# A change to a kernel

A Trainium2 kernel in raw Bass. Each change is traced through the code before it is run; then its result is given, and at the end why.

## The inputs

The reference program's inputs, by name, type and shape:

~~~text
x: float32 [32, 32, 512]
itok_B_0_23: int32 [32]
itok_B_0_2: int32 [32]
L0_cond_W: float32 [512, 512]
L0_cond_b: float32 [512]
L0_cond_lora_As: float32 [32, 512, 16]
L0_cond_lora_Bs: float32 [32, 16, 512]
L0_attn_Wq: float32 [512, 512]
L0_attn_Wk: float32 [512, 128]
L0_attn_Wv: float32 [512, 128]
L0_attn_Wo: float32 [512, 512]
L0_attn_cos: float32 [512, 16]
L0_attn_sin: float32 [512, 16]
L0_cond2_W: float32 [512, 512]
L0_cond2_lora_A: float32 [5, 512, 32]
L0_cond2_lora_B_w: float32 [512, 32]
L0_ffn_router_w: float32 [4, 512]
L0_ffn_A: float32 [4, 16, 512]
L0_ffn_B: float32 [4, 512, 16]
~~~

## The kernel

This version passes the check below. Parts that the changes do not touch are left out, as marked.

~~~python
from contextlib import ExitStack
import numpy as np
import concourse.bass as bass
from concourse import mybir
F32 = mybir.dt.float32
F32R = mybir.dt.float32r
I32 = mybir.dt.int32
ALU = mybir.AluOpType
ACT = mybir.ActivationFunctionType
AX = mybir.AxisListType
P = 128
B, T, D = 32, 32, 512
KT = D // P
G = 4
SEQ = B // G
TOK = SEQ * T
TT = TOK // P
HD, NG, PH = 16, 8, 4
R1, R2 = 16, 32
SLOTS, LABELS = 32, 5
E, R = 4, 16
EW = E * R + E
PAIRS = SEQ // 2
NEG = -3.0e38
ACT_SLOTS = 2
C_ID, C_ROT, C_CAUSAL, C_KG, C_SLOT, C_LABEL, C_VG, C_TRI, C_N = 0, 128, 256, 288, 296, 304, 308, 324, 340
# ... lines 27 to 43 left out
def program(nc, x, slot_ids, label_ids, cW, cb, lA, lB, wq, wk, wv, wo, cos, sin, w2, a2, bw, rw, fA, fB, consts, out):
    ctx = ExitStack()
    with ctx:
        def sb(name, shape, dt=F32):
            return ctx.enter_context(nc.sbuf_tensor(name, shape, dt))
        def sem(name):
            return ctx.enter_context(nc.semaphore(name))
        K = sb("K", [P, C_N])
# ... lines 52 to 54 left out
        WT = [sb(f"WT{i}", [P, KT, D], F32R) for i in "hl"]
# ... lines 56 to 65 left out
        RA = sb("RA", [EW, D])
        RAT = sb("RAT", [P, KT, EW])
        RT = sb("RT", [P, KT, EW])
# ... lines 69 to 71 left out
        BT = sb("BT", [E * R, D])
# ... lines 73 to 75 left out
        CS = sb("CS", [P, 2, T])
# ... lines 77 to 97 left out
        PT = sb("PT", [P, 2, 2, 2, P])
        cT = [sb(f"cT{i}", [P, PH, SEQ, T], F32R) for i in "hl"]
        xres = sb("xres", [P, TT, D])
        x1 = sb("x1", [P, TT, D])
# ... lines 102 to 105 left out
        mid = sb("mid", [P, TT, EW])
        m1 = sb("m1", [P, TT])
        lm = sb("lm", [P, TT, E])
        gt = sb("gt", [P, TT, E, E])
        eq = sb("eq", [P, TT, E, E])
        rk = sb("rk", [P, TT, E])
        le = sb("le", [P, TT, E])
        gw = sb("gw", [P, TT, E])
        gs = sb("gs", [P, TT])
        gr = sb("gr", [P, TT])
        gate = sb("gate", [P, TT, E])
        mg = sb("mg", [P, TT, P])
        mgT = sb("mgT", [E * R, TT, P])
        bank = [ctx.enter_context(nc.psum_tensor(f"bank{i}", [P, 512], F32)) for i in range(8)]
        FR, SMALL, SC, PTB, CTX, OUT = bank[0:2], bank[2], bank[3:5], bank[5], bank[6], bank[7]
        TB = [OUT, PTB]
        d_ids, d_K, d_cs, d_W, d_b, d_q, d_k, d_v, d_o, d_w2, d_bw, d_ra, d_bf = map(
            sem, "d_ids d_K d_cs d_W d_b d_q d_k d_v d_o d_w2 d_bw d_ra d_bf".split())
        d_x, d_slot, d_xres, d_a2, d_out = map(sem, "d_x d_slot d_xres d_a2 d_out".split())
# ... lines 125 to 131 left out
        rotk_ps, rotq_ps, k_sin, q_sin, k_cos, q_cos, k_rope, q_rope, kbd_sb, vr_ps, vbd_sb = map(
            sem, "rotk_ps rotq_ps k_sin q_sin k_cos q_cos k_rope q_rope kbd_sb vr_ps vbd_sb".split())
        sc_ps, masked, maxed, shifted, exped, summed, recip, normed, pt_ps, pt_sb, ctx_ps, ctx_sb = map(
            sem, "sc_ps masked maxed shifted exped summed recip normed pt_ps pt_sb ctx_ps ctx_sb".split())
        wo_ps, x1_sb, x1T_ps, x1T_sb, low_ps, low_sb, mid_ps, mid_sb = map(
            sem, "wo_ps x1_sb x1T_ps x1T_sb low_ps low_sb mid_ps mid_sb".split())
        g_step, g_exp, g_mid, mgT_ps, mgT_sb, dl_ps, fin_sb = map(
            sem, "g_step g_exp g_mid mgT_ps mgT_sb dl_ps fin_sb".split())
        ident = K[:, C_ID:C_ID + P]
        rot = K[:, C_ROT:C_ROT + P]
        xg = x.rearrange("(g t p) s d -> g p t (s d)", g=G, p=4) if False else x
        def load_slots(eng, g, seqs=range(SEQ)):
            for s in seqs:
                slot = eng.value_load(ids[0:1, 0, bass.ds(g * SEQ + s, 1)], min_val=0, max_val=SLOTS - 1)
# ... lines 146 to 151 left out
        def _(sp):
            xf = x.rearrange("(g t s) u d -> g t (s u) d", g=G, t=TT)
            of = out.rearrange("(g t s) u d -> g t (s u) d", g=G, t=TT)
            def load_x(g):
                for t in range(TT):
                    sp.dma_start(xin[:, t, :], xf[bass.ds(g, 1), t].rearrange("a p d -> p (a d)")).then_inc(d_x, 16)
            def load_labels(g):
                for s in range(SEQ):
                    label = sp.value_load(ids[0:1, 1, bass.ds(g * SEQ + s, 1)], min_val=0, max_val=LABELS - 1)
                    sp.dma_start(A2n[:, s].rearrange("p k r -> p (k r)"),
                                 a2[bass.ds(label, 1)].rearrange("a (p k) r -> p (a k r)", k=KT)).then_inc(d_a2, 16)
            def load_xres(g):
                for t in range(TT):
                    sp.dma_start(xres[:, t, :], xf[bass.ds(g, 1), t].rearrange("a p d -> p (a d)")).then_inc(d_xres, 16)
            def front_loads(g):
                sp.wait_ge(xT_ps, 2 * g)
                load_x(g)
                sp.wait_ge(A1_l, g)
                sp.wait_ge(y_ps, 2 * g)
                load_slots(sp, g)
            def back_loads(g):
                sp.wait_ge(x1_sb, TT * g)
                load_xres(g)
                sp.wait_ge(a2_laid, g)
                load_labels(g)
            def store(g):
                sp.wait_ge(fin_sb, TT * (g + 1))
                for t in range(TT):
                    sp.dma_start(of[bass.ds(g, 1), t].rearrange("a p d -> p (a d)"), x1[:, t, :]).then_inc(d_out, 16)
            sp.dma_start(ids[:, 0], slot_ids.rearrange("(a b) -> a b", a=1)).then_inc(d_ids, 16)
            sp.dma_start(ids[:, 1], label_ids.rearrange("(a b) -> a b", a=1)).then_inc(d_ids, 16)
            load_x(0)
            sp.dma_start(bias[:], cb.rearrange("(c p) -> p c", p=P), allow_slow_non_contiguous=True).then_inc(d_b, 16)
            sp.wait_ge(d_ids, 32)
            load_slots(sp, 0, range(ACT_SLOTS, SEQ))
# ... lines 187 to 190 left out
            sp.dma_start(RA[0:E * R], fA.rearrange("e r d -> (e r) d")).then_inc(d_ra, 16)
            sp.dma_start(RA[E * R:EW], rw).then_inc(d_ra, 16)
            sp.wait_ge(WT_l, KT)
            sp.dma_start(W2[:], w2.rearrange("(c p) i -> p c i", p=P)).then_inc(d_w2, 16)
# ... lines 195 to 203 left out
            with sp.Fori(0, G - 2) as g:
                front_loads(g + 2)
                back_loads(g + 1)
                store(g)
            back_loads(G - 1)
            store(G - 2)
            store(G - 1)
            sp.wait_ge(d_out, 16 * TT * G)
        @block.scalar
        def _(act):
            act.dma_start(K[:], consts).then_inc(d_K, 16)
            for c in range(KT):
                act.dma_start(Wn[:, c], cW[P * c:P * (c + 1)]).then_inc(d_W, 16)
            act.dma_start(Wqn[:], wq.rearrange("(c p) n -> p c n", p=P)).then_inc(d_q, 16)
            act.wait_ge(d_ids, 32)
            load_slots(act, 0, range(ACT_SLOTS))
            def copy(dst, src):
                return nc.scalar.copy(dst, src)
            def lay_adapters(g):
                act.wait_ge(d_slot, 16 * 2 * SEQ * (g + 1))
                if not (isinstance(g, int) and g == 0):
                    act.wait_ge(h_ps, g)
                copy(A1[0][:].rearrange("p k s r -> p s k r"), A1n[:]).then_inc(a1_laid, 1)
            def lay_labels(g):
                act.wait_ge(d_a2, 16 * SEQ * (g + 1))
                if not (isinstance(g, int) and g == 0):
                    act.wait_ge(low_ps, TT * g)
                copy(A2[:].rearrange("p k s r -> p s k r"), A2n[:]).then_inc(a2_laid, 1)
            def x_cols(g):
                for h in range(2):
                    act.wait_ge(xT_ps, 2 * g + h + 1)
                    copy(xT[0][:, 2 * h:2 * h + 2].rearrange("p k t -> p (k t)"), FR[h][:]).then_inc(xT_sb, 1)
            def y_cols(g, h):
                act.wait_ge(y_ps, 2 * g + h + 1)
                for c in (2 * h, 2 * h + 1):
                    nc.scalar.activation(yT[:, c, :], FR[h][:, (c % 2) * TOK:(c % 2 + 1) * TOK], ACT.Identity,
                                         bias=bias[:, c:c + 1]).then_inc(y_sb, 1)
            def q_cols(g, h):
                act.wait_ge(q_ps, 2 * g + h + 1)
                copy(qk[:, 2 * h:2 * h + 2].rearrange("p k t -> p (k t)"), FR[h][:]).then_inc(q_sb, 1)
            def kv_cols(g):
                act.wait_ge(kv_ps, g + 1)
                copy(qk[:, PH, :], SMALL[:, 0:TOK]).then_inc(kv_sb, 1)
                copy(v[:].rearrange("p t n -> p (t n)"), SMALL[:, TOK:2 * TOK]).then_inc(kv_sb, 1)
            def exp(g, j):
                act.wait_ge(shifted, PAIRS * g + j + 1)
                nc.scalar.activation(ex[:, j].rearrange("p a b -> p (a b)"), sm[:, j % 2].rearrange("p a b -> p (a b)"),
                                     ACT.Exp, scale=HD ** -0.5).then_inc(exped, 1)
            def pt_copy(g, j):
                act.wait_ge(pt_ps, PAIRS * g + j + 1)
                copy(PT[:, j % 2].rearrange("p a b c -> p (a b c)"), PTB[:]).then_inc(pt_sb, 1)
            def ctx_copy(g, j):
                act.wait_ge(ctx_ps, PAIRS * g + j + 1)
                copy(cT[0][:, :, 2 * j:2 * j + 2, :].rearrange("p h s t -> p s h t"),
                     CTX[:, 0:2 * P].rearrange("p (s h t) -> p s h t", s=2, h=PH)).then_inc(ctx_sb, 1)
            def x1_cols(g, t):
                act.wait_ge(x1T_ps, TT * g + t + 1)
                copy(x1T[:, t].rearrange("p k n -> p (k n)"), TB[t][:]).then_inc(x1T_sb, 1)
            def gate_exp(g):
                act.wait_ge(g_step, 10 * g + 2)
                nc.scalar.activation(le[:].rearrange("p t e -> p (t e)"), lm[:].rearrange("p t e -> p (t e)"),
                                     ACT.Exp).then_inc(g_exp, 1)
            def mgT_copy(g):
                for t in range(TT):
                    act.wait_ge(mgT_ps, TT * g + t + 1)
                    copy(mgT[:, t], TB[t][0:E * R, 0:P]).then_inc(mgT_sb, 1)
            def both(a, b, first=False):
                if a is not None:
                    lay_adapters(a)
                    x_cols(a)
                if first:
                    y_cols(a, 0)
                    exp(b, 0)
                    exp(b, 1)
                else:
                    exp(b, 0)
                    gate_exp(b - 1)
                    if a is not None:
                        y_cols(a, 0)
                    exp(b, 1)
                    mgT_copy(b - 1)
                if a is not None:
                    y_cols(a, 1)
                pt_copy(b, 0)
                ctx_copy(b, 0)
                exp(b, 2)
                lay_labels(b)
                pt_copy(b, 1)
                ctx_copy(b, 1)
                exp(b, 3)
                if a is not None:
                    q_cols(a, 0)
                pt_copy(b, 2)
                ctx_copy(b, 2)
                if a is not None:
                    q_cols(a, 1)
                pt_copy(b, 3)
                ctx_copy(b, 3)
                if a is not None:
                    kv_cols(a)
                x1_cols(b, 0)
                x1_cols(b, 1)
            x_cols(0)
            for k in range(KT):
                act.wait_ge(w_ps, k + 1)
                copy(WT[0][:, k], bank[3 + k][:]).then_inc(WT_h, 1)
            lay_adapters(0)
            act.wait_ge(d_b, 16)
            y_cols(0, 0)
            y_cols(0, 1)
            q_cols(0, 0)
            q_cols(0, 1)
            kv_cols(0)
            act.wait_ge(w_ps, KT + 2)
            copy(RAT[:].rearrange("p c n -> p (c n)"), OUT[:, 0:KT * EW]).then_inc(w_sb, 1)
            act.wait_ge(d_o, 16 * NG)
            for h in range(PH):
                copy(Wo[0][:, h], Won[:, h]).then_inc(Wo_h, 1)
            act.wait_ge(w_ps, KT + 3)
            copy(RT[:].rearrange("p c n -> p (c n)"), PTB[:, 0:KT * EW]).then_inc(w_sb, 1)
            copy(C4[:], PTB[:, KT * EW:(KT + 1) * EW]).then_inc(w_sb, 1)
            act.wait_ge(w_ps, KT + 4)
            nc.scalar.mul(BT[:].rearrange("q (p k) -> q k p", k=KT),
                          CTX[0:E * R].rearrange("q (k p) -> q k p", k=KT), 4.0).then_inc(w_sb, 1)
            both(1, 0, first=True)
            with act.Fori(1, G - 1) as g:
                both(g + 1, g)
            both(None, G - 1)
            gate_exp(G - 1)
            mgT_copy(G - 1)
        @block.gpsimd
        def _(pool):
            def adapters_rest(g):
                pool.wait_ge(a1_laid, g + 1)
                if not (isinstance(g, int) and g == 0):
                    pool.wait_ge(h_ps, g)
                nc.gpsimd.tensor_tensor(A1[1][:].rearrange("p k s r -> p s k r"), A1n[:],
                                        A1[0][:].bitcast(F32).rearrange("p k s r -> p s k r"), ALU.subtract).then_inc(A1_l, 1)
            def norm(g, j):
                pool.wait_ge(recip, PAIRS * g + j + 1)
                nc.gpsimd.tensor_tensor(ex[:, j], ex[:, j],
                                        ri[:, j, :, None].broadcast_to((P, 2 * NG, T)), ALU.mult).then_inc(normed, 1)
            def times_cos(dst, src, n):
                return nc.gpsimd.tensor_tensor(dst, src, CS[:, 0, None, :].broadcast_to((P, n, T)), ALU.mult)
            def q_times_cos(g, h):
                pool.wait_ge(q_sb, 2 * g + h + 1)
                s = slice(2 * h, 2 * h + 2)
                times_cos(qkc[:, s].rearrange("p h (s t) -> p (h s) t", t=T),
                          qk[:, s].rearrange("p h (s t) -> p (h s) t", t=T), 2 * SEQ).then_inc(q_cos, 1)
            def k_times_cos(g):
                pool.wait_ge(kv_sb, 2 * g + 1)
                times_cos(qkc[:, PH].rearrange("p (s t) -> p s t", t=T),
                          qk[:, PH].rearrange("p (s t) -> p s t", t=T), SEQ).then_inc(k_cos, 1)
            def k_sum(g):
                pool.wait_ge(k_sin, g + 1)
                pool.wait_ge(k_cos, g + 1)
                nc.gpsimd.tensor_tensor(kr[:], qkc[:, PH], qks[:, PH], ALU.add).then_inc(k_rope, 1)
            def q_sum(g, h):
                pool.wait_ge(q_sin, 2 * g + h + 1)
                pool.wait_ge(q_cos, 2 * g + h + 1)
                s = slice(2 * h, 2 * h + 2)
                nc.gpsimd.tensor_tensor(qr[:, :, s, :].rearrange("p s h t -> p h s t"),
                                        qkc[:, s].rearrange("p h (s t) -> p h s t", t=T),
                                        qks[:, s].rearrange("p h (s t) -> p h s t", t=T), ALU.add).then_inc(q_rope, 1)
            def k_blocks(g, j):
                if j == 0:
# ... lines 370 to 399 left out
        def _(dve):
            V = nc.vector
            def x_rest(g):
                for h in range(2):
                    dve.wait_ge(xT_sb, 2 * g + h + 1)
                    V.tensor_tensor(xT[1][:, 2 * h:2 * h + 2].rearrange("p k t -> p (k t)"), FR[h][:],
                                    xT[0][:, 2 * h:2 * h + 2].bitcast(F32).rearrange("p k t -> p (k t)"),
                                    ALU.subtract).then_inc(xT_l, 1)
            def y_split(g, h):
                for c in (2 * h, 2 * h + 1):
                    dve.wait_ge(y_sb, KT * g + c + 1)
                    V.tensor_copy(yS[0][:, c], yT[:, c]).then_inc(yT_h, 1)
                    dve.wait_ge(yT_h, KT * g + c + 1)
                    V.tensor_tensor(yS[1][:, c], yT[:, c], yS[0][:, c].bitcast(F32), ALU.subtract).then_inc(yT_l, 1)
            def ctx_rest(g, j):
                dve.wait_ge(ctx_sb, PAIRS * g + j + 1)
                V.tensor_tensor(cT[1][:, :, 2 * j:2 * j + 2, :].rearrange("p h s t -> p s h t"),
                                CTX[:, 0:2 * P].rearrange("p (s h t) -> p s h t", s=2, h=PH),
                                cT[0][:, :, 2 * j:2 * j + 2, :].bitcast(F32).rearrange("p h s t -> p s h t"),
                                ALU.subtract).then_inc(cT_l, 1)
            def adapter_mask(g):
                dve.wait_ge(h_ps, g + 1)
                V.tensor_tensor(hT[:].rearrange("p (s t) -> p s t", t=T), SMALL[:, 0:TOK].rearrange("p (s t) -> p s t", t=T),
                                K[:, C_SLOT:C_SLOT + SEQ, None].broadcast_to((P, SEQ, T)), ALU.mult).then_inc(h_sb, 1)
            def shift(g, j):
                dve.wait_ge(sc_ps, PAIRS * g + j + 1)
                V.tensor_tensor(sm[:, j % 2], SC[j % 2][:].rearrange("p (a s) -> p a s", s=T),
                                K[:, None, C_CAUSAL:C_CAUSAL + T].broadcast_to((P, 2 * NG, T)), ALU.add).then_inc(masked, 1)
                dve.wait_ge(masked, PAIRS * g + j + 1)
                V.tensor_reduce(mx[:, j], sm[:, j % 2], AX.X, ALU.max).then_inc(maxed, 1)
                dve.wait_ge(maxed, PAIRS * g + j + 1)
                V.tensor_tensor(sm[:, j % 2], sm[:, j % 2], mx[:, j, :, None].broadcast_to((P, 2 * NG, T)),
                                ALU.subtract).then_inc(shifted, 1)
            def sums(g, j):
                dve.wait_ge(exped, PAIRS * g + j + 1)
                V.tensor_reduce(su[:, j], ex[:, j], AX.X, ALU.add).then_inc(summed, 1)
                dve.wait_ge(summed, PAIRS * g + j + 1)
                V.reciprocal(ri[:, j], su[:, j]).then_inc(recip, 1)
            def times_sin(dst, src, n):
                return V.tensor_tensor(dst, src, CS[:, 1, None, :].broadcast_to((P, n, T)), ALU.mult)
            def k_times_sin(g):
                dve.wait_ge(rotk_ps, g + 1)
                times_sin(qks[:, PH].rearrange("p (s t) -> p s t", t=T),
                          SMALL[:, 0:TOK].rearrange("p (s t) -> p s t", t=T), SEQ).then_inc(k_sin, 1)
            def q_times_sin(g, h):
                dve.wait_ge(rotq_ps, 2 * g + h + 1)
                times_sin(qks[:, 2 * h:2 * h + 2].rearrange("p h (s t) -> p (h s) t", t=T),
                          FR[h][:].rearrange("p (a t) -> p a t", t=T), 2 * SEQ).then_inc(q_sin, 1)
            def v_blocks(g, t):
                dve.wait_ge(vr_ps, TT * g + t + 1)
                for half in range(2):
                    V.tensor_tensor(Vbd[:, half, 4 * t:4 * t + 4].rearrange("p s (g d) -> p s g d", d=HD),
                                    SMALL[:].rearrange("p (s g d) -> p s g d", s=4, d=HD),
                                    K[:, None, C_VG + NG * half:C_VG + NG * (half + 1), None].broadcast_to((P, 4, NG, HD)),
                                    ALU.mult).then_inc(vbd_sb, 1)
            def residual(g, t):
                dve.wait_ge(wo_ps, TT * g + t + 1)
                dve.wait_ge(d_xres, 16 * (TT * g + TT))
                if not (isinstance(g, int) and g == 0):
                    dve.wait_ge(d_out, 16 * TT * g)
                V.tensor_tensor(x1[:, t], TB[t][:], xres[:, t], ALU.add).then_inc(x1_sb, 1)
            def label_mask(g, t):
                dve.wait_ge(low_ps, TT * g + t + 1)
                V.tensor_tensor(lT[:, t].rearrange("p (s t) -> p s t", t=T), TB[t][:, 0:P].rearrange("p (s t) -> p s t", t=T),
                                K[:, C_LABEL:C_LABEL + 4, None].broadcast_to((P, 4, T)), ALU.mult).then_inc(low_sb, 1)
            def gates(g):
                def step(n, ins):
                    ins.then_inc(g_step, 1)
                    dve.wait_ge(g_step, 10 * g + n)
                for t in range(TT):
                    dve.wait_ge(mid_ps, TT * g + t + 1)
                    V.tensor_copy(mid[:, t], TB[t][:, 0:EW]).then_inc(mid_sb, 1)
                dve.wait_ge(mid_sb, TT * g + TT)
                lg = mid[:, :, E * R:EW]
                of_j, of_e = lg[:, :, None, :].broadcast_to((P, TT, E, E)), lg[:, :, :, None].broadcast_to((P, TT, E, E))
                step(1, V.tensor_reduce(m1[:], lg, AX.X, ALU.max))
                step(2, V.tensor_tensor(lm[:], lg, m1[:, :, None].broadcast_to((P, TT, E)), ALU.subtract))
                step(3, V.tensor_tensor(eq[:], of_j, of_e, ALU.is_equal))
                step(4, V.tensor_tensor(eq[:], eq[:], K[:, None, C_TRI:C_TRI + E * E].rearrange("p a (e j) -> p a e j", e=E)
                                        .broadcast_to((P, TT, E, E)), ALU.mult))
                step(5, V.tensor_tensor(gt[:], of_j, of_e, ALU.is_gt))
                step(6, V.tensor_tensor(gt[:], gt[:], eq[:], ALU.add))
                step(7, V.tensor_reduce(rk[:], gt[:], AX.X, ALU.add))
                dve.wait_ge(g_exp, g + 1)
                step(8, V.scalar_tensor_tensor(out=gw[:], in0=rk[:], scalar=1.5, in1=le[:], op0=ALU.is_lt, op1=ALU.mult))
                step(9, V.tensor_reduce(gs[:], gw[:], AX.X, ALU.add))
                step(10, V.reciprocal(gr[:], gs[:]))
                V.tensor_tensor(gate[:], gw[:], gr[:, :, None].broadcast_to((P, TT, E)), ALU.mult).then_inc(g_mid, 1)
                dve.wait_ge(g_mid, (TT + 1) * g + 1)
                for t in range(TT):
                    V.tensor_tensor(mg[:, t, 0:E * R].rearrange("p (e r) -> p e r", e=E), mid[:, t, 0:E * R].rearrange("p (e r) -> p e r", e=E),
                                    gate[:, t, :, None].broadcast_to((P, E, R)), ALU.mult).then_inc(g_mid, 1)
            def finish(g):
                for n, t in enumerate((1, 0)):
                    dve.wait_ge(dl_ps, TT * g + n + 1)
                    V.tensor_tensor(x1[:, t], TB[t][:], x1[:, t], ALU.add).then_inc(fin_sb, 1)
            def both(a, b, first=False):
                if a is not None:
                    x_rest(a)
                if not first:
                    shift(b, 0)
                if a is not None:
                    adapter_mask(a)
                if first:
                    shift(b, 0)
                else:
                    gates(b - 1)
                shift(b, 1)
                sums(b, 0)
                if a is not None:
                    y_split(a, 0)
                sums(b, 1)
                if not first:
                    finish(b - 1)
                if a is not None:
                    y_split(a, 1)
                shift(b, 2)
                ctx_rest(b, 0)
                sums(b, 2)
                shift(b, 3)
                ctx_rest(b, 1)
                sums(b, 3)
                ctx_rest(b, 2)
                ctx_rest(b, 3)
                if a is not None:
                    k_times_sin(a)
                residual(b, 0)
                if a is not None:
                    q_times_sin(a, 0)
                    q_times_sin(a, 1)
                residual(b, 1)
                if a is not None:
                    v_blocks(a, 0)
                label_mask(b, 0)
                if a is not None:
                    v_blocks(a, 1)
                label_mask(b, 1)
            V.memset(mg[:], 0.0)
            x_rest(0)
            for k in range(KT):
                dve.wait_ge(WT_h, k + 1)
                V.tensor_tensor(WT[1][:, k], bank[3 + k][:], WT[0][:, k].bitcast(F32), ALU.subtract).then_inc(WT_l, 1)
            dve.wait_ge(d_K, 16)
            V.tensor_copy(spread[:], ident.rearrange("p (s t) -> p s t", s=4)[:, :, None, :].broadcast_to((P, 4, 4, T))).then_inc(spread_laid, 1)
            dve.wait_ge(d_q, 16)
            for c in range(KT):
# ... lines 546 to 548 left out
                V.tensor_tensor(Wq[1][:, c].rearrange("p h (g d) -> p h g d", g=NG), wide,
                                Wq[0][:, c].bitcast(F32).rearrange("p h (g d) -> p h g d", g=NG), ALU.subtract).then_inc(wq_laid, 1)
            adapter_mask(0)
            dve.wait_ge(d_cs, 32)
            V.tensor_copy(cs8[:], cs[:, :, None, :].broadcast_to((T, 2, NG, HD))).then_inc(cs_laid, 1)
            y_split(0, 0)
            y_split(0, 1)
# ... lines 556 to 559 left out
            dve.wait_ge(Wk_h, 1)
            V.tensor_tensor(Wk[1][:], Wkn[:], Wk[0][:].bitcast(F32), ALU.subtract).then_inc(Wk_l, 1)
            dve.wait_ge(d_bw, 16)
            V.tensor_copy(Bw4[:], Bw[:, :, None, :].broadcast_to((P, KT, 4, R2))).then_inc(bw_laid, 1)
            dve.wait_ge(d_bf, 16)
            V.tensor_copy(Bk[:], Bf[:].rearrange("p e k r -> p k e r")).then_inc(bf_laid, 1)
            dve.wait_ge(q_sb, 2)
            V.tensor_tensor(qkc[:, 2:4].rearrange("p h (s t) -> p (h s) t", t=T), qk[:, 2:4].rearrange("p h (s t) -> p (h s) t", t=T),
                            CS[:, 0, None, :].broadcast_to((P, 2 * SEQ, T)), ALU.mult).then_inc(q_cos, 1)
            k_times_sin(0)
            q_times_sin(0, 0)
# ... lines 571 to 573 left out
            for h in range(PH):
                dve.wait_ge(Wo_h, h + 1)
                V.tensor_tensor(Wo[1][:, h], Won[:, h], Wo[0][:, h].bitcast(F32), ALU.subtract).then_inc(Wo_l, 1)
            both(1, 0, first=True)
            with dve.Fori(1, G - 1) as g:
                both(g + 1, g)
            both(None, G - 1)
            gates(G - 1)
            finish(G - 1)
        @block.tensor
        def _(pe):
            def mm(dst, lhsT, rhs, start, stop):
                return nc.tensor.matmul(dst, lhsT, rhs, start=start, stop=stop)
            def mm3(dst, lhsT, rhs, start, stop):
                mm(dst, lhsT[0], rhs[0], start, False)
                mm(dst, lhsT[0], rhs[1], False, False)
                return mm(dst, lhsT[1], rhs[0], False, stop)
            def tr(dst, src, n=P):
                return nc.tensor.transpose(dst, src, ident[0:n, 0:n])
            def x_transposes(g):
                pe.wait_ge(d_x, 16 * (TT * g + TT))
                for h in range(2):
                    for k in (2 * h, 2 * h + 1):
                        for t in range(TT):
                            c = (k % 2) * TOK + t * P
                            i = tr(FR[h][:, c:c + P], xin[:, t, k:D:KT])
                    i.then_inc(xT_ps, 1)
            def adapter_in(g):
                pe.wait_ge(xT_l, 2 * g + 2)
                pe.wait_ge(A1_l, g + 1)
                for k in range(KT):
                    i = mm3(SMALL[:, 0:TOK], [w[:, k].rearrange("p s r -> p (s r)") for w in A1],
                            [z[:, k] for z in xT], k == 0, k == KT - 1)
                i.then_inc(h_ps, 1)
            def y_base(g, h):
                for c in (2 * h, 2 * h + 1):
                    dst = FR[h][:, (c % 2) * TOK:(c % 2 + 1) * TOK]
                    for k in range(KT):
                        w, z = [w[:, k, P * c:P * (c + 1)] for w in WT], [z[:, k] for z in xT]
                        for n, (u, r) in enumerate(((0, 0), (0, 1), (1, 0))):
                            if isinstance(g, int) and g == 0 and c == 0 and n == 0:
                                pe.wait_ge(WT_l, k + 1)
                            nc.tensor.matmul(dst, w[u], z[r], start=(c % 2 == 0 and k == 0 and n == 0), stop=False,
                                             skip_group_check=True)
            def y_adapter(g, h):
                if h == 0:
                    pe.wait_ge(h_sb, g + 1)
                for c in (2 * h, 2 * h + 1):
                    dst = FR[h][:, (c % 2) * TOK:(c % 2 + 1) * TOK]
                    i = nc.tensor.matmul(dst, B1[:, P * c:P * (c + 1)], hT[:], start=False, stop=True, skip_group_check=True)
                i.then_inc(y_ps, 1)
            def y_tiles(g, h):
                y_base(g, h)
                y_adapter(g, h)
            def q_tiles(g, h):
                if h == 0:
                    pe.wait_ge(yT_l, KT * (g + 1))
                for q in (2 * h, 2 * h + 1):
                    dst = FR[h][:, (q % 2) * TOK:(q % 2 + 1) * TOK]
                    for c in range(KT):
                        i = mm3(dst, [w[:, c, q] for w in Wq], [z[:, c] for z in yS], c == 0, c == KT - 1)
                i.then_inc(q_ps, 1)
            def kv_tiles(g):
                for c in range(KT):
                    mm3(SMALL[:, 0:TOK], [w[:, c] for w in Wk], [z[:, c] for z in yS], c == 0, c == KT - 1)
                for t in range(TT):
                    for c in range(KT):
                        i = mm(SMALL[:, TOK + P * t:TOK + P * (t + 1)], yT[:, c, P * t:P * (t + 1)], Wv[:, c],
                               c == 0, c == KT - 1)
                i.then_inc(kv_ps, 1)
            def rotate_k(g):
                pe.wait_ge(kv_sb, 2 * g + 2)
                mm(SMALL[:, 0:TOK], rot, qk[:, PH], True, True).then_inc(rotk_ps, 1)
            def rotate_q(g):
                for h in range(2):
                    pe.wait_ge(q_sb, 2 * g + h + 1)
                    mm(FR[h][:], rot, qk[:, 2 * h:2 * h + 2].rearrange("p h t -> p (h t)"), True, True).then_inc(rotq_ps, 1)
            def v_spread(g, t):
                if t == 0:
                    pe.wait_ge(k_sin, g + 1)
                else:
                    pe.wait_ge(vbd_sb, 2 * TT * g + 2)
                for s in range(4):
                    i = mm(SMALL[:, P * s:P * (s + 1)],
                           spread[:, s].rearrange("p a t -> p (a t)"), v[:, t], True, True)
                i.then_inc(vr_ps, 1)
            def scores(g, j):
                if j < 2:
                    pe.wait_ge(q_rope, 2 * g + 2)
                    if not (isinstance(g, int) and g == 0):
                        pe.wait_ge(masked, PAIRS * g - 2 + j + 1)
                else:
                    pe.wait_ge(masked, PAIRS * g + j - 1)
                pe.wait_ge(kbd_sb, PAIRS * g + j + 1)
                for s in range(2):
                    i = mm(SC[j % 2][:, 2 * P * s:2 * P * (s + 1)], qr[:, 2 * j + s].rearrange("p h t -> p (h t)"),
                           Kbd[:, 2 * j + s].rearrange("p g t -> p (g t)"), True, True)
                i.then_inc(sc_ps, 1)
            def p_transposes(g, j):
                pe.wait_ge(normed, PAIRS * g + j + 1)
                if j > 0:
                    pe.wait_ge(pt_sb, PAIRS * g + j)
                for s in range(2):
                    for half in range(2):
                        c = (2 * s + half) * P
                        i = tr(PTB[:, c:c + P], ex[:, j].rearrange("p a t -> p (a t)")[:, c:c + P])
                i.then_inc(pt_ps, 1)
            def context(g, j):
                pe.wait_ge(pt_sb, PAIRS * g + j + 1)
                if j == 0:
                    pe.wait_ge(vbd_sb, 2 * TT * (g + 1))
                else:
                    pe.wait_ge(cT_l, PAIRS * g + j)
                for s in range(2):
                    for half in range(2):
                        i = mm(CTX[:, P * s:P * (s + 1)], Vbd[:, half, 2 * j + s], PT[:, j % 2, s, half], half == 0, half == 1)
                i.then_inc(ctx_ps, 1)
            def project(g, t):
                pe.wait_ge(cT_l, PAIRS * g + 2 * (t + 1))
                if isinstance(g, int) and g == 0 and t == 0:
                    pe.wait_ge(Wo_l, PH)
                for h in range(PH):
                    i = mm3(TB[t][:], [c[:, h, 4 * t:4 * t + 4].rearrange("p s t -> p (s t)") for c in cT],
                            [w[:, h] for w in Wo], h == 0, h == PH - 1)
                i.then_inc(wo_ps, 1)
            def x1_transposes(g, t):
                pe.wait_ge(x1_sb, TT * g + t + 1)
                for k in range(KT):
                    i = tr(TB[t][:, P * k:P * (k + 1)], x1[:, t, k:D:KT])
                i.then_inc(x1T_ps, 1)
            def label_in(g, t):
                pe.wait_ge(x1T_sb, TT * g + t + 1)
                pe.wait_ge(a2_laid, g + 1)
                for k in range(KT):
                    i = mm(TB[t][:, 0:P], A2[:, k, 4 * t:4 * t + 4].rearrange("p s r -> p (s r)"), x1T[:, t, k], k == 0, k == KT - 1)
                i.then_inc(low_ps, 1)
            def mid_logits(g, t):
                pe.wait_ge(low_sb, TT * g + t + 1)
                for k in range(KT):
                    mm(TB[t][:, 0:EW], x1T[:, t, k], RT[:, k], k == 0, False)
                mm(TB[t][:, 0:EW], lT[:, t], C4[:], False, True).then_inc(mid_ps, 1)
            def mid_transposes(g):
                for t in range(TT):
                    pe.wait_ge(g_mid, (TT + 1) * g + t + 2)
                    tr(TB[t][:, 0:P], mg[:, t]).then_inc(mgT_ps, 1)
            def deltas(g):
                pe.wait_ge(mgT_sb, TT * (g + 1))
                for t in (1, 0):
                    mm(TB[t][:], mgT[:, t], BT[:], True, True).then_inc(dl_ps, 1)
            def both(a, b, first=False):
                if a is not None:
                    x_transposes(a)
                if not first:
                    scores(b, 0)
                    scores(b, 1)
                if a is not None:
                    adapter_in(a)
                    y_tiles(a, 0)
                if first:
                    scores(b, 0)
                    scores(b, 1)
                if a is not None:
                    y_base(a, 1)
                if not first:
                    mid_transposes(b - 1)
                if a is not None:
                    y_adapter(a, 1)
                if not first:
                    deltas(b - 1)
                scores(b, 2)
                if not first:
                    pe.wait_ge(fin_sb, TT * (b - 1) + 1)
                p_transposes(b, 0)
                context(b, 0)
                scores(b, 3)
                p_transposes(b, 1)
                context(b, 1)
                if a is not None:
                    q_tiles(a, 0)
                p_transposes(b, 2)
                context(b, 2)
                if a is not None:
                    q_tiles(a, 1)
                p_transposes(b, 3)
                if a is not None:
                    kv_tiles(a)
                context(b, 3)
                if a is not None:
                    rotate_k(a)
                if not first:
                    pe.wait_ge(fin_sb, TT * b)
                project(b, 0)
                if a is not None:
                    rotate_q(a)
                project(b, 1)
                x1_transposes(b, 0)
                if a is not None:
                    v_spread(a, 0)
                x1_transposes(b, 1)
                label_in(b, 0)
                if a is not None:
                    v_spread(a, 1)
                label_in(b, 1)
                mid_logits(b, 0)
                mid_logits(b, 1)
            pe.wait_ge(d_K, 16)
            x_transposes(0)
            pe.wait_ge(d_W, 16 * KT)
# ... lines 782 to 821 left out
                i = tr(CTX[0:E * R, P * c:P * (c + 1)], Bk[:, c].rearrange("p e r -> p (e r)"))
            i.then_inc(w_ps, 1)
            pe.wait_ge(w_sb, 5)
            both(1, 0, first=True)
            with pe.Fori(1, G - 1) as g:
                both(g + 1, g)
            both(None, G - 1)
            mid_transposes(G - 1)
            deltas(G - 1)
_INS = ["x", "itok_B_0_23", "itok_B_0_2", "L0_cond_W", "L0_cond_b", "L0_cond_lora_As", "L0_cond_lora_Bs",
        "L0_attn_Wq", "L0_attn_Wk", "L0_attn_Wv", "L0_attn_Wo", "L0_attn_cos", "L0_attn_sin",
        "L0_cond2_W", "L0_cond2_lora_A", "L0_cond2_lora_B_w", "L0_ffn_router_w", "L0_ffn_A", "L0_ffn_B"]
def kernel(**inputs):
    import concourse.bacc as bacc
    from concourse.bass_utils import run_bass_kernel_spmd
    nc = bacc.Bacc("TRN2", target_bir_lowering=False, num_devices=1)
    arrays, args = {}, []
    for name in _INS:
        a = np.ascontiguousarray(inputs[name])
        arrays[name] = a
        args.append(nc.dram_tensor(name, a.shape, mybir.dt.from_np(a.dtype), kind="ExternalInput").ap())
    arrays["constants"] = shape_constants()
    args.append(nc.dram_tensor("constants", (P, C_N), F32, kind="ExternalInput").ap())
    args.append(nc.dram_tensor("out", (B, T, D), F32, kind="ExternalOutput").ap())
# ... lines 846 to 849 left out
~~~

## The check

Each version is built for the chip and then run in the instruction-level simulator with its race detector on. The run must end, and the outputs must be finite and agree with the reference within bounds. A version can fail by a data race, a semaphore race, a deadlock, NaN or inf, wrong values, a read of memory that it has not written, or a refusal by the build. The simulator fills memory that was never written with NaN and refuses most reads of bytes that still belong to an earlier tile.

## Change 1, to the kernel above

~~~diff
--- before.py
+++ after.py
@@ -135,8 +135,8 @@
             sem, "sc_ps masked maxed shifted exped summed recip normed pt_ps pt_sb ctx_ps ctx_sb".split())
         wo_ps, x1_sb, x1T_ps, x1T_sb, low_ps, low_sb, mid_ps, mid_sb = map(
             sem, "wo_ps x1_sb x1T_ps x1T_sb low_ps low_sb mid_ps mid_sb".split())
-        g_step, g_exp, g_mid, mgT_ps, mgT_sb, dl_ps, fin_sb = map(
-            sem, "g_step g_exp g_mid mgT_ps mgT_sb dl_ps fin_sb".split())
+        g_step, g_exp, gated, g_mid, mgT_ps, mgT_sb, dl_ps, fin_sb = map(
+            sem, "g_step g_exp gated g_mid mgT_ps mgT_sb dl_ps fin_sb".split())
         ident = K[:, C_ID:C_ID + P]
         rot = K[:, C_ROT:C_ROT + P]
         xg = x.rearrange("(g t p) s d -> g p t (s d)", g=G, p=4) if False else x
@@ -207,7 +207,9 @@
                 store(g)
             back_loads(G - 1)
             store(G - 2)
-            store(G - 1)
+            for t in range(TT):
+                sp.wait_ge(fin_sb, TT * (G - 1) + t + 1)
+                sp.dma_start(of[G - 1, t], x1[:, t, :]).then_inc(d_out, 16)
             sp.wait_ge(d_out, 16 * TT * G)
         @block.scalar
         def _(act):
@@ -259,18 +261,18 @@
             def x1_cols(g, t):
                 act.wait_ge(x1T_ps, TT * g + t + 1)
                 copy(x1T[:, t].rearrange("p k n -> p (k n)"), TB[t][:]).then_inc(x1T_sb, 1)
-            def gate_exp(g):
-                act.wait_ge(g_step, 10 * g + 2)
-                nc.scalar.activation(le[:].rearrange("p t e -> p (t e)"), lm[:].rearrange("p t e -> p (t e)"),
+            def gate_exp(g, t=None):
+                n, ts = (0, slice(0, TT)) if t is None else (t, slice(t, t + 1))
+                act.wait_ge(g_step, 10 * (g + n) + 2)
+                nc.scalar.activation(le[:, ts].rearrange("p t e -> p (t e)"), lm[:, ts].rearrange("p t e -> p (t e)"),
                                      ACT.Exp).then_inc(g_exp, 1)
-            def mgT_copy(g):
-                for t in range(TT):
+            def mgT_copy(g, t=None):
+                for t in range(TT) if t is None else (t,):
                     act.wait_ge(mgT_ps, TT * g + t + 1)
                     copy(mgT[:, t], TB[t][0:E * R, 0:P]).then_inc(mgT_sb, 1)
             def both(a, b, first=False):
-                if a is not None:
-                    lay_adapters(a)
-                    x_cols(a)
+                lay_adapters(a)
+                x_cols(a)
                 if first:
                     y_cols(a, 0)
                     exp(b, 0)
@@ -278,29 +280,24 @@
                 else:
                     exp(b, 0)
                     gate_exp(b - 1)
-                    if a is not None:
-                        y_cols(a, 0)
+                    y_cols(a, 0)
                     exp(b, 1)
                     mgT_copy(b - 1)
-                if a is not None:
-                    y_cols(a, 1)
+                y_cols(a, 1)
                 pt_copy(b, 0)
                 ctx_copy(b, 0)
+                pt_copy(b, 1)
                 exp(b, 2)
-                lay_labels(b)
-                pt_copy(b, 1)
+                q_cols(a, 0)
                 ctx_copy(b, 1)
                 exp(b, 3)
-                if a is not None:
-                    q_cols(a, 0)
                 pt_copy(b, 2)
+                lay_labels(b)
+                q_cols(a, 1)
                 ctx_copy(b, 2)
-                if a is not None:
-                    q_cols(a, 1)
                 pt_copy(b, 3)
+                kv_cols(a)
                 ctx_copy(b, 3)
-                if a is not None:
-                    kv_cols(a)
                 x1_cols(b, 0)
                 x1_cols(b, 1)
             x_cols(0)
@@ -328,9 +325,28 @@
             both(1, 0, first=True)
             with act.Fori(1, G - 1) as g:
                 both(g + 1, g)
-            both(None, G - 1)
-            gate_exp(G - 1)
-            mgT_copy(G - 1)
+            b = G - 1
+            exp(b, 0)
+            gate_exp(b - 1)
+            exp(b, 1)
+            mgT_copy(b - 1)
+            exp(b, 2)
+            pt_copy(b, 0)
+            ctx_copy(b, 0)
+            pt_copy(b, 1)
+            exp(b, 3)
+            lay_labels(b)
+            ctx_copy(b, 1)
+            pt_copy(b, 2)
+            x1_cols(b, 0)
+            ctx_copy(b, 2)
+            pt_copy(b, 3)
+            ctx_copy(b, 3)
+            gate_exp(b, 0)
+            mgT_copy(b, 0)
+            x1_cols(b, 1)
+            gate_exp(b, 1)
+            mgT_copy(b, 1)
         @block.gpsimd
         def _(pool):
             def adapters_rest(g):
@@ -462,57 +478,55 @@
                 dve.wait_ge(low_ps, TT * g + t + 1)
                 V.tensor_tensor(lT[:, t].rearrange("p (s t) -> p s t", t=T), TB[t][:, 0:P].rearrange("p (s t) -> p s t", t=T),
                                 K[:, C_LABEL:C_LABEL + 4, None].broadcast_to((P, 4, T)), ALU.mult).then_inc(low_sb, 1)
-            def gates(g):
-                def step(n, ins):
+            def gates(g, one=None):
+                tiles = range(TT) if one is None else (one,)
+                n, ts, nt = (0, slice(0, TT), TT) if one is None else (one, slice(one, one + 1), 1)
+                def step(i, ins):
                     ins.then_inc(g_step, 1)
-                    dve.wait_ge(g_step, 10 * g + n)
-                for t in range(TT):
+                    dve.wait_ge(g_step, 10 * (g + n) + i)
+                for t in tiles:
                     dve.wait_ge(mid_ps, TT * g + t + 1)
                     V.tensor_copy(mid[:, t], TB[t][:, 0:EW]).then_inc(mid_sb, 1)
-                dve.wait_ge(mid_sb, TT * g + TT)
-                lg = mid[:, :, E * R:EW]
-                of_j, of_e = lg[:, :, None, :].broadcast_to((P, TT, E, E)), lg[:, :, :, None].broadcast_to((P, TT, E, E))
-                step(1, V.tensor_reduce(m1[:], lg, AX.X, ALU.max))
-                step(2, V.tensor_tensor(lm[:], lg, m1[:, :, None].broadcast_to((P, TT, E)), ALU.subtract))
-                step(3, V.tensor_tensor(eq[:], of_j, of_e, ALU.is_equal))
-                step(4, V.tensor_tensor(eq[:], eq[:], K[:, None, C_TRI:C_TRI + E * E].rearrange("p a (e j) -> p a e j", e=E)
-                                        .broadcast_to((P, TT, E, E)), ALU.mult))
-                step(5, V.tensor_tensor(gt[:], of_j, of_e, ALU.is_gt))
-                step(6, V.tensor_tensor(gt[:], gt[:], eq[:], ALU.add))
-                step(7, V.tensor_reduce(rk[:], gt[:], AX.X, ALU.add))
-                dve.wait_ge(g_exp, g + 1)
-                step(8, V.scalar_tensor_tensor(out=gw[:], in0=rk[:], scalar=1.5, in1=le[:], op0=ALU.is_lt, op1=ALU.mult))
-                step(9, V.tensor_reduce(gs[:], gw[:], AX.X, ALU.add))
-                step(10, V.reciprocal(gr[:], gs[:]))
-                V.tensor_tensor(gate[:], gw[:], gr[:, :, None].broadcast_to((P, TT, E)), ALU.mult).then_inc(g_mid, 1)
-                dve.wait_ge(g_mid, (TT + 1) * g + 1)
-                for t in range(TT):
+                dve.wait_ge(mid_sb, TT * g + tiles[-1] + 1)
+                lg = mid[:, ts, E * R:EW]
+                of_j, of_e = lg[:, :, None, :].broadcast_to((P, nt, E, E)), lg[:, :, :, None].broadcast_to((P, nt, E, E))
+                step(1, V.tensor_reduce(m1[:, ts], lg, AX.X, ALU.max))
+                step(2, V.tensor_tensor(lm[:, ts], lg, m1[:, ts, None].broadcast_to((P, nt, E)), ALU.subtract))
+                step(3, V.tensor_tensor(eq[:, ts], of_j, of_e, ALU.is_equal))
+                step(4, V.tensor_tensor(eq[:, ts], eq[:, ts], K[:, None, C_TRI:C_TRI + E * E].rearrange("p a (e j) -> p a e j", e=E)
+                                        .broadcast_to((P, nt, E, E)), ALU.mult))
+                step(5, V.tensor_tensor(gt[:, ts], of_j, of_e, ALU.is_gt))
+                step(6, V.tensor_tensor(gt[:, ts], gt[:, ts], eq[:, ts], ALU.add))
+                step(7, V.tensor_reduce(rk[:, ts], gt[:, ts], AX.X, ALU.add))
+                dve.wait_ge(g_exp, g + n + 1)
+                step(8, V.scalar_tensor_tensor(out=gw[:, ts], in0=rk[:, ts], scalar=1.5, in1=le[:, ts], op0=ALU.is_lt, op1=ALU.mult))
+                step(9, V.tensor_reduce(gs[:, ts], gw[:, ts], AX.X, ALU.add))
+                step(10, V.reciprocal(gr[:, ts], gs[:, ts]))
+                V.tensor_tensor(gate[:, ts], gw[:, ts], gr[:, ts, None].broadcast_to((P, nt, E)), ALU.mult).then_inc(gated, 1)
+                dve.wait_ge(gated, g + n + 1)
+                for t in tiles:
                     V.tensor_tensor(mg[:, t, 0:E * R].rearrange("p (e r) -> p e r", e=E), mid[:, t, 0:E * R].rearrange("p (e r) -> p e r", e=E),
                                     gate[:, t, :, None].broadcast_to((P, E, R)), ALU.mult).then_inc(g_mid, 1)
-            def finish(g):
-                for n, t in enumerate((1, 0)):
+            def finish(g, order=(1, 0)):
+                for n, t in enumerate(order):
                     dve.wait_ge(dl_ps, TT * g + n + 1)
                     V.tensor_tensor(x1[:, t], TB[t][:], x1[:, t], ALU.add).then_inc(fin_sb, 1)
             def both(a, b, first=False):
-                if a is not None:
-                    x_rest(a)
+                x_rest(a)
                 if not first:
                     shift(b, 0)
-                if a is not None:
-                    adapter_mask(a)
+                adapter_mask(a)
                 if first:
                     shift(b, 0)
                 else:
                     gates(b - 1)
                 shift(b, 1)
                 sums(b, 0)
-                if a is not None:
-                    y_split(a, 0)
+                y_split(a, 0)
                 sums(b, 1)
                 if not first:
                     finish(b - 1)
-                if a is not None:
-                    y_split(a, 1)
+                y_split(a, 1)
                 shift(b, 2)
                 ctx_rest(b, 0)
                 sums(b, 2)
@@ -521,18 +535,14 @@
                 sums(b, 3)
                 ctx_rest(b, 2)
                 ctx_rest(b, 3)
-                if a is not None:
-                    k_times_sin(a)
+                k_times_sin(a)
                 residual(b, 0)
-                if a is not None:
-                    q_times_sin(a, 0)
-                    q_times_sin(a, 1)
+                q_times_sin(a, 0)
+                q_times_sin(a, 1)
                 residual(b, 1)
-                if a is not None:
-                    v_blocks(a, 0)
+                v_blocks(a, 0)
                 label_mask(b, 0)
-                if a is not None:
-                    v_blocks(a, 1)
+                v_blocks(a, 1)
                 label_mask(b, 1)
             V.memset(mg[:], 0.0)
             x_rest(0)
@@ -577,9 +587,28 @@
             both(1, 0, first=True)
             with dve.Fori(1, G - 1) as g:
                 both(g + 1, g)
-            both(None, G - 1)
-            gates(G - 1)
-            finish(G - 1)
+            b = G - 1
+            shift(b, 0)
+            gates(b - 1)
+            shift(b, 1)
+            sums(b, 0)
+            finish(b - 1)
+            sums(b, 1)
+            shift(b, 2)
+            shift(b, 3)
+            ctx_rest(b, 0)
+            sums(b, 2)
+            ctx_rest(b, 1)
+            sums(b, 3)
+            residual(b, 0)
+            label_mask(b, 0)
+            ctx_rest(b, 2)
+            ctx_rest(b, 3)
+            gates(b, 0)
+            residual(b, 1)
+            label_mask(b, 1)
+            gates(b, 1)
+            finish(b, (0, 1))
         @block.tensor
         def _(pe):
             def mm(dst, lhsT, rhs, start, stop):
@@ -712,67 +741,56 @@
                 for k in range(KT):
                     mm(TB[t][:, 0:EW], x1T[:, t, k], RT[:, k], k == 0, False)
                 mm(TB[t][:, 0:EW], lT[:, t], C4[:], False, True).then_inc(mid_ps, 1)
-            def mid_transposes(g):
-                for t in range(TT):
-                    pe.wait_ge(g_mid, (TT + 1) * g + t + 2)
-                    tr(TB[t][:, 0:P], mg[:, t]).then_inc(mgT_ps, 1)
-            def deltas(g):
-                pe.wait_ge(mgT_sb, TT * (g + 1))
-                for t in (1, 0):
-                    mm(TB[t][:], mgT[:, t], BT[:], True, True).then_inc(dl_ps, 1)
+            def mid_transpose(g, t):
+                pe.wait_ge(g_mid, TT * g + t + 1)
+                tr(TB[t][:, 0:P], mg[:, t]).then_inc(mgT_ps, 1)
+            def delta(g, t, copied=TT):
+                pe.wait_ge(mgT_sb, TT * g + copied)
+                mm(TB[t][:], mgT[:, t], BT[:], True, True).then_inc(dl_ps, 1)
             def both(a, b, first=False):
-                if a is not None:
-                    x_transposes(a)
+                x_transposes(a)
                 if not first:
                     scores(b, 0)
                     scores(b, 1)
-                if a is not None:
-                    adapter_in(a)
-                    y_tiles(a, 0)
+                adapter_in(a)
+                y_tiles(a, 0)
                 if first:
                     scores(b, 0)
                     scores(b, 1)
-                if a is not None:
-                    y_base(a, 1)
+                y_base(a, 1)
                 if not first:
-                    mid_transposes(b - 1)
-                if a is not None:
-                    y_adapter(a, 1)
+                    mid_transpose(b - 1, 0)
+                    mid_transpose(b - 1, 1)
+                y_adapter(a, 1)
                 if not first:
-                    deltas(b - 1)
+                    delta(b - 1, 1)
+                    delta(b - 1, 0)
                 scores(b, 2)
                 if not first:
                     pe.wait_ge(fin_sb, TT * (b - 1) + 1)
                 p_transposes(b, 0)
+                scores(b, 3)
                 context(b, 0)
-                scores(b, 3)
                 p_transposes(b, 1)
+                q_tiles(a, 0)
                 context(b, 1)
-                if a is not None:
-                    q_tiles(a, 0)
                 p_transposes(b, 2)
+                q_tiles(a, 1)
                 context(b, 2)
-                if a is not None:
-                    q_tiles(a, 1)
                 p_transposes(b, 3)
-                if a is not None:
-                    kv_tiles(a)
+                kv_tiles(a)
                 context(b, 3)
-                if a is not None:
-                    rotate_k(a)
+                rotate_k(a)
                 if not first:
                     pe.wait_ge(fin_sb, TT * b)
                 project(b, 0)
-                if a is not None:
-                    rotate_q(a)
+                rotate_q(a)
                 project(b, 1)
                 x1_transposes(b, 0)
-                if a is not None:
-                    v_spread(a, 0)
+                v_spread(a, 0)
                 x1_transposes(b, 1)
                 label_in(b, 0)
-                if a is not None:
-                    v_spread(a, 1)
+                v_spread(a, 1)
                 label_in(b, 1)
                 mid_logits(b, 0)
                 mid_logits(b, 1)
@@ -825,9 +843,36 @@
             both(1, 0, first=True)
             with pe.Fori(1, G - 1) as g:
                 both(g + 1, g)
-            both(None, G - 1)
-            mid_transposes(G - 1)
-            deltas(G - 1)
+            b = G - 1
+            scores(b, 0)
+            scores(b, 1)
+            mid_transpose(b - 1, 0)
+            mid_transpose(b - 1, 1)
+            scores(b, 2)
+            delta(b - 1, 1)
+            delta(b - 1, 0)
+            scores(b, 3)
+            pe.wait_ge(fin_sb, TT * b)
+            p_transposes(b, 0)
+            context(b, 0)
+            p_transposes(b, 1)
+            context(b, 1)
+            p_transposes(b, 2)
+            project(b, 0)
+            context(b, 2)
+            p_transposes(b, 3)
+            x1_transposes(b, 0)
+            context(b, 3)
+            label_in(b, 0)
+            mid_logits(b, 0)
+            project(b, 1)
+            mid_transpose(b, 0)
+            x1_transposes(b, 1)
+            delta(b, 0, 1)
+            label_in(b, 1)
+            mid_logits(b, 1)
+            mid_transpose(b, 1)
+            delta(b, 1)
 _INS = ["x", "itok_B_0_23", "itok_B_0_2", "L0_cond_W", "L0_cond_b", "L0_cond_lora_As", "L0_cond_lora_Bs",
         "L0_attn_Wq", "L0_attn_Wk", "L0_attn_Wv", "L0_attn_Wo", "L0_attn_cos", "L0_attn_sin",
         "L0_cond2_W", "L0_cond2_lora_A", "L0_cond2_lora_B_w", "L0_ffn_router_w", "L0_ffn_A", "L0_ffn_B"]
~~~

### Trace

1. Hunks in order.
 - Semaphores: `gated` is new.
 - SP: the last `store` is split by tile, waiting on `fin_sb` 7 and then 8.
 - ACT helpers: `gate_exp` and `mgT_copy` take an optional tile.
 - ACT `both`: `pt_copy(b, 1)`, `q_cols`, `lay_labels` and `kv_cols` move. A hand-written tail for b = 3 follows.
 - DVE: `gates` gets tile slices, its `gate` increment moves to `gated`, and `finish` takes an order. The `None` tests go. A new tail interleaves `residual`, `label_mask`, `ctx_rest` and `gates`.
 - PE: `mid_transpose` and `delta` work per tile. In `both`, `scores(b, 3)` precedes `context(b, 0)`, and the q and kv tiles come before contexts 1, 2 and 3. A new tail uses OUT, PTB and CTX.

2. Do the renumbered gate semaphores agree? For g = 0..2, `step` waits `10 * (g + 0) + i`, giving 1..30. `gates(3, 0)` gives 31..40 and `gates(3, 1)` gives 41..50. `gate_exp(3, t)` waits 32, then 42. `g_exp` is waited at 4 and 5, and `gated` likewise at 4 and 5, with one increment per call. `g_mid` now counts two per g, and `mid_transpose` waits `TT * g + t + 1`: 1, 2, ..., 7, 8. `mid_sb` for single tiles is waited at 7 and 8. All match.

3. Are the slices legal and filled? `m1[:, ts, None]` has shape (128, 1, 1) and broadcasts to (128, 1, 4). `eq[:, ts]` is (128, 1, 4, 4), equal to its broadcast partners. `le[:, ts]` is written by `gate_exp(b, t)` for the same t before step 8. The VectorE operands in these steps keep their dtypes and memories. In `mgT_copy`, the range expression is evaluated with the argument before the loop rebinds `t`. Nothing is wrong here.

4. Is the final store sound? `finish(b, (0, 1))` waits `dl_ps` 7 and then 8, and PE issues `delta(b, 0, 1)` before `delta(b, 1)`. `fin_sb` 7 therefore means x1 tile 0. `of[G - 1, t]` is (128, 512), like `x1[:, t, :]`. `residual(3, ·)` waits `d_out` 96, which is the six DMAs of g = 0..2. The last two are issued only after `fin_sb` 7, which follows both residuals, so the count cannot be met early.

5. Does the reordered `both` still turn, say b = 1, a = 2?
 - PE: `p_transposes(1, 0)`, `scores(1, 3)` (masked 6, from `shift(1, 1)`), `context(1, 0)`, `p_transposes(1, 1)`, `q_tiles(2, 0)`.
 - The q tiles wait `yT_l` 12, from `y_split(2, 1)`, which DVE issues before `shift(1, 2)`.
 - ACT: `pt_copy(1, 1)`, `exp(1, 2)`, `q_cols(2, 0)`, `ctx_copy(1, 1)`, `exp(1, 3)`. `shift(1, 3)` needs exped 7 and `sc_ps` 8, both already reachable.
 - `context(1, 3)` waits `cT_l` 7 from `ctx_rest(1, 2)`. DVE reaches it after `sums(1, 3)`, with no wait on later PE work.
 The pool schedule is left out in part, but the printed PE, ACT and DVE orders show no cycle.

6. Could PT or PTB be overwritten early in that body? `PT[:, j % 2]` is rewritten for j = 2 after ACT's `ctx_copy(b, 0)`, and for j = 3 after `ctx_copy(b, 1)`, so the context matmul that read the slot has finished. `p_transposes(b, j)` waits `pt_sb` for j - 1. `kv_cols` rewrites `v` after `ctx_copy(b, 0)`, and `context(b, 0)` needed all `vbd_sb`, so the spreads have finished. `lay_labels` still waits `low_ps` 2b before rewriting A2, and `label_in` waits `a2_laid` b + 1. These close.

7. Tail, first half, b = 3. `scores(3, 2)` waits masked 13 and `scores(3, 3)` waits 14. DVE runs `shift(3, 0)`, `gates(2)`, `shift(3, 1)`, `sums(3, 0)`, `finish(2)`. `finish(2)` needs `dl_ps` 6, whose deltas need ACT's `mgT_copy(2)`, issued after `exp(3, 1)`. `shift(3, 2)` and `shift(3, 3)` follow `sums(3, 0)` and `sums(3, 1)`, so `sm` slots 0 and 1 have been read by exp. PE passes `fin_sb` 6 and begins the transposes. No cycle yet.

8. Tail, middle. After `ctx_rest(3, 0)` and `ctx_rest(3, 1)`, `cT_l` is 12 + 2 = 14. `project(3, 0)` waits 14 and passes. `context(3, 2)` waits `PAIRS * g + j` = 14 and passes once `pt_sb` is 15. DVE finishes `sums(3, 3)` and `residual(3, 0)`, which raises `x1_sb` to 7. PE issues `p_transposes(3, 3)` and `x1_transposes(3, 0)`. ACT does `x1_cols(3, 0)`, `ctx_copy(3, 2)` and `pt_copy(3, 3)`, bringing `ctx_sb` to 15 and `pt_sb` to 16.

9. Can PE's next item, `context(b, 3)`, start? It has j = 3, so it executes `pe.wait_ge(cT_l, PAIRS * g + j)`: 15. The fifteenth increment comes from `ctx_rest(3, 2)`. On DVE that call stands behind `label_mask(b, 0)`, whose first line is `dve.wait_ge(low_ps, TT * g + t + 1)`: 7. `low_ps` stands at 6 after three groups of two `label_in` calls. Its seventh increment is on `label_in(3, 0)`, which PE issues after `context(b, 3)`.

10. Does anything else break that loop? `cT_l` is incremented only in `ctx_rest`, and `low_ps` only in `label_in`. The omitted setup lines run before the loops, and the waits for groups 0..2 fix their base at zero. The Trainium skill's architecture page says each engine has its own instruction stream and that engines synchronize only through semaphores. DVE therefore cannot step past `label_mask`, and PE cannot step past the context wait. The old tail issued all four `ctx_rest` calls before either `label_mask`; the new one does not. ACT stops too, at `ctx_copy(3, 3)`, waiting for `ctx_ps` 16.

11. The rest of the tail: `gates(b, 0)` before `residual(b, 1)`, and `mid_transpose(b, 0)` before `x1_transposes(b, 1)`, lie beyond the stop and are never reached. In the parts reached, the OUT and CTX overwrites are closed by `g_mid`, `mgT_sb`, `fin_sb`, `x1_sb` and `cT_l`.

12. Weighing: one fault, and it does not depend on timing. PE waits for `cT_l` 15 while DVE waits for `low_ps` 7, and each increment sits behind the other's wait. Groups 0 to 2 should complete without a race visible in the printed code. The forecast is a hang in the final group, before its gates or stores.

Verdict before the run: it deadlocks (chance of passing: 2 in 100).

### Result

The version deadlocked.

~~~text
DeadlockException: Deadlock detected!
simulate(): machine quiescent with 38 timeline(s) still parked — deadlock:
  core 0 I-1180: parked on SemWait { wait: SyncWait { sync_type: semaphore, id: 170, ant_name: Some("ctx_ps"), wait_mode: sem_ge_imm, wait_value: Some(16), wait_reg: None }, receive_overhead_ns: 8 }
  core 0 I-1750: parked on SemWait { wait: SyncWait { sync_type: semaphore, id: 176, ant_name: Some("low_ps"), wait_mode: sem_ge_imm, wait_value: Some(7), wait_reg: None }, receive_overhead_ns: 7 }
[cut]
~~~

## Trying a fix

Step 9 found this cycle, and step 10 its consequence. The message matches: I-1750 awaits `low_ps` 7, DVE's `label_mask(b, 0)`; I-1180 awaits `ctx_ps` 16, ACT's `ctx_copy(b, 3)`. PE's `cT_l` 15 wait is not in the cut print. `ctx_rest(b, 2)` must precede the mask.

~~~diff
--- before.py
+++ after.py
@@ -602,6 +602,6 @@
             sums(b, 3)
             residual(b, 0)
+            ctx_rest(b, 2)
             label_mask(b, 0)
-            ctx_rest(b, 2)
             ctx_rest(b, 3)
             gates(b, 0)
~~~

`ctx_rest(b, 2)` needs `ctx_sb` 15, which needs only `context(b, 2)` and `x1_cols(b, 0)`, both reachable after `residual(b, 0)`. It raises `cT_l` to 15, so `context(b, 3)` and then `label_in(b, 0)` run. The remaining tail, never reached before, is the risk: its gate counts and its reuse of OUT and PTB. Those waits trace through to `fin_sb` 8 without a cycle or an open overwrite, so a pass is likely. Chance of passing: 90 in 100.

The patched version passed the check.

The run confirms that the swap lets the remaining tail finish in the simulator; the patched version was not run on a chip. It cures the fault and keeps the interleaving, giving up only the mask's place ahead of `ctx_rest(b, 2)`. The cause's "must precede the mask" is too strong: by the code, moving `context(b, 3)` behind `label_in(b, 0)` on PE would also break the cycle.

## Why change 1 failed

The rule comes from the code: two engines hang when each one's wait needs an increment that stands behind the other's wait in program order. The engines synchronize only through semaphores, so a chip would hang as well (not run). Before the change, `both(None, G - 1)` kept PE's contexts and DVE's `ctx_rest` calls ahead of the label work. DVE's `low_ps` wait still needed PE to pass its contexts, but no context wait needed DVE to pass `label_mask`, so there was no cycle.

The trace in hindsight. Steps 9 and 10 decided it, and step 10's claim that ACT stops at `ctx_copy(3, 3)` is in the message. Step 5 left the pool order partly open. The passing run of the patched version settles for the simulator that this order and the rest of the tail, including what step 11 left beyond the stop, run through; it settles nothing about a chip.

To carry over. When work is reordered by hand on several engines, as in this tail, write the engine orders side by side and, for each wait, find its increment and check that the increment does not stand behind a wait that needs this engine's later work.
